# A change to a kernel

A Trainium2 kernel in raw Bass. Each change is traced through the code before it is run; then its result is given, and at the end why.

## The inputs

The reference program's inputs, by name, type and shape:

~~~text
x: float32 [4, 256, 256]
ctx_512: float32 [4, 256, 64]
L0_xattn_W0: float32 [8, 64, 32]
L0_xattn_a_self0: float32 [8, 32]
L0_xattn_a_neigh0: float32 [8, 32]
L0_xattn_b0: float32 [8, 32]
L0_xattn_W1: float32 [8, 256, 32]
L0_xattn_a_self1: float32 [8, 32]
L0_xattn_a_neigh1: float32 [8, 32]
L0_xattn_b1: float32 [8, 32]
L0_ffn_gate_w: float32 [16, 256]
L0_ffn_w_gate: float32 [16, 256, 176]
L0_ffn_w_up: float32 [16, 256, 176]
L0_ffn_w_down: float32 [16, 176, 256]
L0_ffn_sw_gate: float32 [256, 352]
L0_ffn_sw_up: float32 [256, 352]
L0_ffn_sw_down: float32 [352, 256]
L1_xattn_Wq: float32 [2048, 256]
L1_xattn_w_kc_q: float32 [16, 128, 192]
L1_xattn_w_kc_kv: float32 [16, 128, 64]
L1_xattn_W_qr: float32 [16, 192, 64]
L1_xattn_W_kr: float32 [16, 64, 64]
L1_xattn_Wo: float32 [256, 2048]
L1_ffn_w13: float32 [1408, 256]
L1_ffn_w2: float32 [256, 704]
L1_ffn_norm_w: float32 [704]
~~~

## The kernel

This version passes the check below. Parts that the changes do not touch are left out, as marked.

~~~python
from contextlib import ExitStack
import numpy as np
import concourse.bass as bass
from concourse import mybir
F32 = mybir.dt.float32
F16 = mybir.dt.float16
BF16 = mybir.dt.bfloat16
U32 = mybir.dt.uint32
ALU = mybir.AluOpType
ACT = mybir.ActivationFunctionType
AX_X = mybir.AxisListType.X
P = 128
B, S, D = 4, 256, 256
T = B * S
NT = T // P
TB = S // P
KT = D // P
CD = 64
GH, GO = 8, 32
E, TOPK, IE, CAP = 16, 4, 176, 128
IS = 352
AH, AK, AQ, AR = 16, 128, 192, 64
HID = 704
# ... lines 24 to 27 left out
NO_SLOT = 200.0
ZROW = E * CAP
# ... lines 30 to 33 left out
def mix_order():
    at = {0: [("rows", 1)], 1: [("weights", 0)]}
# ... lines 36 to 44 left out
MIX_AT, MIX = mix_order()
def build(nc, a, out):
    ctx = ExitStack()
    with ctx:
        def sb(name, shape, dt=F32):
            return ctx.enter_context(nc.sbuf_tensor(name, shape, dt))
        def sem(name):
            return ctx.enter_context(nc.semaphore(name))
        bank = [ctx.enter_context(nc.psum_tensor(f"bank{i}", [P, 512], F32)) for i in range(8)]
        X = sb("X", [P, NT, D])
        ident = sb("ident", [P, P])
        identh = sb("identh", [P, P], BF16)
        half = sb("half", [P, 2])
        xlnT = sb("xlnT", [P, KT, T])
# ... lines 59 to 62 left out
        xln = sb("xln", [P, TB, D])
# ... lines 64 to 66 left out
        place = [0]
        def at(shape, rows=P, dt=F32):
            n = int(np.prod(shape)) * (1 if dt is F32 else 0.5)
            lo = place[0]
            place[0] += int(n)
            assert place[0] <= 19200, place[0]
            x = work[0:rows, lo:place[0]]
            x = x if dt is F32 else x.bitcast(dt)
            names = "abcd"[:len(shape)]
            return x.rearrange(f"p ({' '.join(names)}) -> p {' '.join(names)}", **dict(zip(names[1:], shape[1:])))
# ... lines 77 to 105 left out
        place[0] = 0
# ... lines 107 to 109 left out
        rep = sb("rep", [P, NT, E + TOPK])
# ... lines 111 to 113 left out
        wgt = sb("wgt", [P, NT, E])
# ... lines 115 to 122 stand in the diff
        idx = sb("idx", [P, NT, TOPK], U32)
        eq = sb("eq", [P, NT, TOPK, E])
        wk = sb("wk", [P, NT, TOPK])
# ... lines 126 to 135 stand in the diff
        wo = arena[:, 4096:8192].rearrange("p (h d) -> p h d", h=AH)
        kcqT = arena[0:96, 8192:12288].rearrange("p (t n) -> p t n", t=2)
        qrT = arena[0:AR, 12288:15360].rearrange("p (h q) -> p h q", h=AH)
        krT = arena[0:AR, 15360:16384].rearrange("p (h c) -> p h c", h=AH)
        kckv = arena[:, 16384:17408].rearrange("p (h c) -> p h c", h=AH)
        xgT = at([KT, E * CAP])
        keyT = xgT[:, 0, 0:T].rearrange("p (b s) -> p b s", b=B)
        zrow = sb("zrow", [1, D])
        sgs = at([512])
        smid = at([3, 512])
# ... lines 146 to 153 left out
        swd = sb("swd", [P, 3, D])
# ... lines 155 to 165 left out
        sind = early[:, 1152:1280].rearrange("p (t c) -> p t c", t=TB)
# ... lines 167 to 175 stand in the diff
        swu = at([KT, IS])
        nwb = arena[:, 4352:4352 + HID]
# ... lines 178 to 185 stand in the diff
        S2 = sb("S2", [P, 2, TB, 2])
# ... lines 187 to 219 left out
        msq = sb("msq", [P, 1])
# ... lines 221 to 226 stand in the diff
        ld_w0 = sem("ld_w0")
# ... lines 228 to 236 left out
        ld_sh = sem("ld_sh")
        ld_w13 = sem("ld_w13")
# ... lines 239 to 241 left out
        st_z = sem("st_z")
# ... lines 243 to 250 left out
        mix_mm = sem("mix_mm")
# ... lines 252 to 267 left out
        rstd_ready = sem("rstd_ready")
        x1_ready = sem("x1_ready")
        xln_ready = sem("xln_ready")
# ... lines 271 to 287 left out
        route_exp_in = sem("route_exp_in")
# ... lines 289 to 297 stand in the diff
        shm_ready = sem("shm_ready")
        shd_mm = sem("shd_mm")
        shd_add = sem("shd_add")
        exg_mm = sem("exg_mm")
# ... lines 302 to 308 left out
        kvT_mm = sem("kvT_mm")
        kvT_ready = sem("kvT_ready")
        kvb_ready = sem("kvb_ready")
        l2_veps = sem("l2_veps")
# ... lines 313 to 322 left out
        en2_ready = sem("en2_ready")
# ... lines 324 to 330 stand in the diff
        x3_ready = sem("x3_ready")
        wsplit_ready = sem("wsplit_ready")
# ... lines 333 to 355 left out
        zero_ready = sem("zero_ready")
        big_ready = sem("big_ready")
        ld_gu = [sem(f"ld_gu{i}") for i in range(NW)]
        ld_dn = [sem(f"ld_dn{i}") for i in range(NW)]
        g_ld = [sem(f"g_ld{i}") for i in range(8)]
        block = ctx.enter_context(nc.Block())
        @block.sync
        def _(sp):
# ... lines 364 to 368 left out
            def load_rows(g):
                sp.dma_start(X[:, g * TB:(g + 1) * TB, :], rows_of[:, g * TB:(g + 1) * TB, :]).then_inc(ld_x[g], 16)
            sp.dma_start(ident[:, :], a["ident"]).then_inc(ld_ident, 16)
# ... lines 372 to 378 left out
            sp.dma_start(iotaf[:, :], a["iota"]).then_inc(ld_const, 16)
# ... lines 380 to 386 left out
            sp.dma_start(swd[0:IS - 2 * P, 2, :], a["swd"][2 * P:IS, :]).then_inc(ld_ffn0, 16)
            sp.dma_start(wq, a["wq"].rearrange("(h k) d -> k h d", k=P)).then_inc(ld_attn, 16)
            sp.dma_start(wo, a["woT"].rearrange("(h k) d -> k h d", k=P)).then_inc(ld_attn, 16)
            sp.dma_start(kcqT, a["kcqT"].rearrange("(t q) n -> q t n", q=96)).then_inc(ld_attn, 16)
# ... lines 391 to 396 stand in the diff
                                 ).then_inc(ld_gu[e % NW], 16)
# ... lines 398 to 400 left out
            sp.wait_ge(agg_mm, 4 * B)
# ... lines 402 to 408 stand in the diff
            sp.dma_start(nwb[:, :], a["nw"].partition_broadcast(P)).then_inc(ld_w13, 16)
            sp.dma_start(w13f, a["w13T"].rearrange("(k p) n -> p k n", p=P)).then_inc(ld_w13, 16)
# ... lines 411 to 419 stand in the diff
                    load_in(e + NW)
                if e >= 2:
                    sp.wait_ge(exo_ready, e - 2 + 1 + 1)
                    sp.dma_start(eout[(e - 2) * CAP:(e - 1) * CAP, :], eoS[:, e % 2, :]).then_inc(st_eout[e % 2], 16)
                    if e - 2 + NW < E:
                        load_down(e - 2 + NW)
            with sp.Fori(0, B) as b:
                for t in range(TB):
                    sp.wait_ge(f_out, b * TB + (t + 1) + 1)
                    sp.dma_start(out[bass.ds(b * S + t * P, P), :], yt[:, t, :]).then_inc(st_out[t], 16)
            sp.wait_ge(st_out[0], 16 * B + 16)
# ... lines 431 to 437 stand in the diff
            pe.sem_inc(et2_mm, 1)
# ... lines 439 to 456 left out
            def mix_turn(what):
                pe.wait_ge(mix_evac, MIX[what] - 1)
# ... lines 459 to 470 left out
            def rows(k):
# ... lines 472 to 547 left out
            def hidden_transposes(k):
# ... lines 549 to 554 left out
                mm.then_inc(mix_mm, 1)
            def ln_transposes(g):
                pe.wait_ge(xln_ready, 2 * g + 2)
                mix_turn(("normed", g))
# ... lines 559 to 565 stand in the diff
            bias_rows()
# ... lines 567 to 657 left out
            for q in range(4):
                pe.wait_ge(nT_evac, q + 1)
                for j in (2 * q, 2 * q + 1):
                    for t in range(2):
                        c = (j % 2 * 2 + t) * P
                        mm = pe.transpose(bank[q][:, c:c + P], nT[:, j, t * P:(t + 1) * P], ident[:, :])
# ... lines 664 to 691 stand in the diff
                    if e >= 3:
                        pe.wait_ge(ext_evac, e - 2)
                    for j in range(2):
                        mm = pe.transpose(bank[2 + g][0:IH, j * CAP:(j + 1) * CAP], midr[:, g, j * IH:(j + 1) * IH],
# ... lines 696 to 706 left out
            def att_ln_transposes(b):
                pe.wait_ge(l2_xln, b * 2 + 2)
                pe.wait_ge(q_evac, b * 8 + 1)
                for k in range(KT):
                    for t in range(TB):
                        c = k * S + t * P
                        mm = pe.transpose(bank[6][:, c:c + P], xln[:, t, k * P:(k + 1) * P], ident[:, :])
                mm.then_inc(l2_T_mm, 1)
            def att_queries(b, j, first=False):
                pe.wait_ge(l2_T_evac, b + 1)
                pe.wait_ge(q_evac, b * 8 + max(j, 1))
                if j % 2 == 1 and not first:
                    pe.wait_ge(x3_ready, b)
                for k in range(KT):
                    mm = pe.matmul(bank[6 + j % 2][:, 0:S], Nw[:, k, j * P:(j + 1) * P], xT3[:, k, :],
                                   start=k == 0, stop=k == 1)
                mm.then_inc(q_mm, 1)
# ... lines 724 to 766 left out
            def kv_transposes(b):
                pe.wait_ge(kvT_ready, 2 * b)
                for t in range(TB):
                    mm = pe.transpose(bank[6][:, t * P:(t + 1) * P],
# ... lines 771 to 807 stand in the diff
                if not first:
# ... lines 809 to 894 left out
        def _(act):
# ... lines 896 to 985 left out
            for q in range(4):
                act.wait_ge(cT_mm, q + 1)
                act.activation(cT[:, 2 * q:2 * q + 2, :].rearrange("p j q -> p (j q)"), bank[q][:, 0:2 * AQ],
                               ACT.Copy).then_inc(cT_evac, 1)
            for q in range(4):
                act.wait_ge(c_mm, q + 1)
                act.activation(cQ[:, 2 * q:2 * q + 2, :, :].rearrange("p j t c -> p (j t c)"),
                               bank[(4, 5, 0, 1)[q]][0:96, :], ACT.Copy).then_inc(c_evac, 1)
            for q in range(2):
                act.wait_ge(dT_mm, q + 1)
                act.activation(dT[:, 4 * q:4 * q + 4, :].rearrange("p j k -> p (j k)"), bank[2 + q][:, :],
                               ACT.Copy).then_inc(dT_evac, 1)
            for q in range(2):
                act.wait_ge(d_mm, q + 1)
                act.activation(dK[:, 4 * q:4 * q + 4, :].rearrange("p j c -> p (j c)"), bank[4 + q][:, :],
                               ACT.Copy).then_inc(d_evac, 1)
            for q in range(4):
                act.wait_ge(nT_mm, q + 1)
                act.activation(nT[:, 2 * q:2 * q + 2, :].rearrange("p j d -> p (j d)"), bank[q][:, :],
                               ACT.Copy).then_inc(nT_evac, 1)
            act.wait_ge(kvr_ready, 1)
            for q in range(4):
                act.wait_ge(p_mm, q + 1)
                act.activation(Pw[:, 2 * q:2 * q + 2, :].rearrange("p j d -> p (j d)"), bank[4 + q % 2][:, :],
                               ACT.Copy).then_inc(p_evac, 1)
            for q in range(4):
                act.wait_ge(n_mm, q + 1)
# ... lines 1013 to 1031 stand in the diff
                    act.activation(eoS[:, e % 2, :], bank[4 + e % 2][:, 0:D], ACT.Copy).then_inc(exo_ready, 1)
            def att_ln_evac(b):
                act.wait_ge(l2_T_mm, b + 1)
                act.wait_ge(q_mm, b * 8 + 1)
                act.activation(xT3[:, :, :].rearrange("p k s -> p (k s)"), bank[6][:, :],
                               ACT.Copy).then_inc(l2_T_evac, 1)
            def att_query_evac(b, j, first=False):
# ... lines 1039 to 1041 left out
                act.activation(qT[:, j, :], bank[6 + j % 2][:, 0:S], ACT.Copy).then_inc(q_evac, 1)
            def att_back_evac(b, j):
                act.wait_ge(et2_mm, b * 16 + (2 * j + 1) + 1)
                act.wait_ge(cx_mm, b * 8 + max(j, 1))
                act.activation(ET2[:, j % 2, 0, :, :].rearrange("p t s -> p (t s)"), bank[2][:, :],
                               ACT.Copy).then_inc(et2_act, 1)
# ... lines 1048 to 1058 left out
            def ff_in_evac(n, g, first=False):
# ... lines 1060 to 1062 left out
                act.activation(q1T[:, g, :], trs[:, 0:KT * P], ACT.Copy).then_inc(f_q1T, 1)
# ... lines 1064 to 1079 left out
            def ff_back_evac(n, g):
                act.wait_ge(f_q2T_mm, n + 1 + 1)
# ... lines 1082 to 1105 stand in the diff
                    att_exp(b, j)
# ... lines 1107 to 1149 left out
        def _(dve):
# ... lines 1151 to 1157 left out
            steps = [0]
            def link(ins, base=0, alone=False):
                steps[0] += 1
                ins.then_inc(dve_step, 1)
                count = base + steps[0]
                if alone:
                    count = dve.to_reg(count)
                    dve.wait_ge(consts_ready, 1)
                dve.wait_ge(dve_step, count)
            def row(b, t):
                return X[:, bass.ds(b * TB + t, 1), :].rearrange("p o d -> p (o d)")
            def layernorm_stats(b, base, veps_sem, keep_at=None):
                stats, var = (mv[:, :, :], veps[:, :]) if keep_at is None else (
                    fstat[:, keep_at, 0:4].rearrange("p (t c) -> p t c", t=TB), fveps[:, keep_at, :])
                for t in range(TB):
                    link(dve.bn_stats(bnst[:, t, :], row(b, t)), base, not isinstance(b, int))
                link(dve.bn_aggr(stats[:, 0, :], bnst[:, 0, :]), base, not isinstance(b, int))
                link(dve.bn_aggr(stats[:, 1, :], bnst[:, 1, :]), base)
                dve.tensor_scalar(var, stats[:, :, 1], LN_EPS, None, ALU.add).then_inc(veps_sem, 1)
            def layernorm_apply(b, base, rstd_sem, count, dst, signal=None):
                dve.wait_ge(rstd_sem, count)
                for t in range(TB):
                    ins = dve.tensor_scalar(dst[:, t, :], row(b, t), mv[:, t, 0:1], rstd[:, t:t + 1],
                                            ALU.subtract, ALU.mult)
                    if signal is None:
                        link(ins, base)
                    else:
                        ins.then_inc(signal, 1)
# ... lines 1186 to 1240 left out
            def normalise_rows(q):
# ... lines 1242 to 1247 left out
                dve.tensor_tensor(Y[:, k % 2, :, c * P:(c + 1) * P].rearrange("p t (h o) -> p t h o", h=4),
                                  both[:, :, 0:P].rearrange("p t (h o) -> p t h o", h=4),
                                  Ri[:, :, :].unsqueeze(3).to_broadcast([P, TB, 4, GO]), ALU.mult).then_inc(y_ready, 1)
            def feat_bias(k):
                dve.wait_ge(mix_mm, MIX["feat", k])
# ... lines 1253 to 1258 left out
            def elu(k):
                dve.wait_ge(y_exp, k + 1)
                dve.scalar_tensor_tensor(Ee[:, k % 2, :, :], Y[:, k % 2, :, :], 0.0, Ee[:, k % 2, :, :], ALU.max,
                                         ALU.subtract).then_inc(h_ready, 1)
                if k == 2 * B - 1:
# ... lines 1264 to 1274 stand in the diff
            dve.wait_ge(abd_zero, 1)
# ... lines 1276 to 1285 left out
            dve.wait_ge(ld_const, 16 * 3)
# ... lines 1287 to 1293 stand in the diff
                    mask_and_largest(2 * s + 1)
# ... lines 1295 to 1312 left out
                if s % (GH // 2) == 2 and (s + 2) // (GH // 2) < B:
                    adjacency((s + 2) // (GH // 2))
                k, h = divmod(s - 10, GH // 2)
                if h == 0 and B <= k < 2 * B:
                    dve.wait_ge(x1_ready, k - B + 1)
# ... lines 1318 to 1329 stand in the diff
            dve.wait_ge(big_ready, 6)
# ... lines 1331 to 1334 left out
            dve.tensor_tensor(prob[:, :, :], Lp[:, :, 0:E], top8[:, :, 4:5].to_broadcast([P, NT, E]),
                              ALU.subtract).then_inc(route_exp_in, 1)
# ... lines 1337 to 1347 left out
            link(dve.tensor_scalar(ssum[:, :], ssum[:, :], 1e-20, None, ALU.add), base)
            link(dve.reciprocal(srec[:, :], ssum[:, :]), base)
            link(dve.tensor_tensor(wgt[:, :, :], wgt[:, :, :], srec[:, :].unsqueeze(2).to_broadcast([P, NT, E]),
                                   ALU.mult), base)
# ... lines 1352 to 1370 stand in the diff
                                   keytop[:, :, 0:TOPK].unsqueeze(3).to_broadcast([P, NT, TOPK, E]),
                                   ALU.is_equal), base)
# ... lines 1373 to 1378 stand in the diff
                    if e >= 3:
                        dve.wait_ge(exd_mm, e - 2 + 1)
                    dve.tensor_copy(midT[:, (e - 1) % 2, :, :].rearrange("p j c -> p (j c)"),
                                    bank[2 + (e - 1) % 2][0:IH, 0:2 * CAP]).then_inc(ext_evac, 1)
                if e < E:
# ... lines 1384 to 1393 stand in the diff
            def att_ln_apply(b):
                dve.wait_ge(l2_rstd, b + 1)
# ... lines 1396 to 1438 stand in the diff
                dve.wait_ge(et2_mm, b * 16 + (2 * j + 2) + 1)
                dve.wait_ge(cx_mm, b * 8 + max(j, 1))
                dve.tensor_copy(ET2[:, j % 2, 1, :, :].rearrange("p t s -> p (t s)"),
                                bank[3][:, :]).then_inc(et2_dve, 1)
            def att_max(b, j, first=False):
                if not first:
                    dve.wait_ge(ex2_ready, b * 32 + (4 * j - 4) + 1)
                for h in range(2):
                    dve.wait_ge(sc_mm, b * 16 + (2 * j + h + 1))
                    dve.tensor_reduce(nmx[:, j % 2, h, :], bank[h][:, :].rearrange("p (t s) -> p t s", t=TB),
                                      AX_X, ALU.max, negate=True).then_inc(mx_ready, 1)
            def att_context_evac(b, j):
                dve.wait_ge(cx_mm, b * 8 + (j + 1) + 1)
                dve.wait_ge(o_mm, b + 1)
                dve.tensor_copy(cxT[:, j, :], bank[4 + j % 2][:, 0:S]).then_inc(cx_evac, 1)
# ... lines 1454 to 1501 left out
            def ff_result(n, b, t):
                dve.wait_ge(f_o_mm, n + 1 + 1)
                dve.wait_ge(st_out[t], b * 16 + 16)
                dve.scalar_tensor_tensor(yt[:, t, :], bank[7][:, 0:D], is2[:, t:t + 1], row(b, t), ALU.mult,
                                         ALU.add).then_inc(f_out, 1)
# ... lines 1507 to 1538 stand in the diff
                att_back_evac(B - 1, j - 2)
                if j < AH // 2:
# ... lines 1541 to 1594 left out
        def _(pool):
# ... lines 1596 to 1602 left out
            def add_rows(k):
# ... lines 1604 to 1609 stand in the diff
                    root((s + 3) // (GH // 2) + 1, veps_ready, rstd_ready)
                k, h = divmod(s - 9, GH // 2)
# ... lines 1612 to 1617 left out
            for b in range(B):
# ... lines 1619 to 1622 left out
                pool.tensor_tensor(d4, k4, cosd[:, :, :], ALU.mult).then_inc(pool_step, 1)
# ... lines 1624 to 1628 left out
                pool.tensor_tensor(d4[:, :, 0:H2], d4[:, :, 0:H2], t4[:, :, 0:H2], ALU.subtract,
                                   ).then_inc(pool_step, 1)
                pool.tensor_tensor(d4[:, :, H2:CD], d4[:, :, H2:CD], t4[:, :, H2:CD], ALU.add,
# ... lines 1632 to 1639 stand in the diff
                pool.tensor_copy(y, w13f).then_inc(w13_part, 1)
# ... lines 1641 to 1657 stand in the diff
                    for h in range(2):
                        pool.tensor_scalar(E2[:, j % 2, t, h, :], E2[:, j % 2, t, h, :],
                                           R2[:, j % 2, h, t:t + 1], 1.0, ALU.mult,
                                           ALU.mult).then_inc(en2_ready, 1)
            normalise(0, 0)
            normalise(0, 1)
            for b in range(B - 1):
# ... lines 1665 to 1672 stand in the diff
                held = pool.to_reg(n + 1 + 1)
                pool.wait_ge(consts_ready, 1)
                pool.wait_ge(f_g_ready, held)
                if not first:
# ... lines 1677 to 1679 left out
                pool.tensor_tensor(weighed[:, :], gated[:, :], nwb[:, :], ALU.mult).then_inc(f_w_ready, 1)
# ... lines 1681 to 1693 left out
def _layouts(inp):
    f = lambda n: np.asarray(inp[n])
    rows = lambda n: f(n).reshape(T, -1)
# ... lines 1697 to 1746 left out
~~~

## The check

Each version is built for the chip and then run in the instruction-level simulator with its race detector on. The run must end, and the outputs must be finite and agree with the reference within bounds. A version can fail by a data race, a semaphore race, a deadlock, NaN or inf, wrong values, a read of memory that it has not written, or a refusal by the build. The simulator fills memory that was never written with NaN and refuses most reads of bytes that still belong to an earlier tile.

## Change 1, to the kernel above

~~~diff
--- before.py
+++ after.py
@@ -115,8 +115,6 @@
         ssum = sb("ssum", [P, NT])
         srec = sb("srec", [P, NT])
         keep = sb("keep", [P, NT, E])
-        slotf = sb("slotf", [P, NT, E])
-        slotv = sb("slotv", [P, NT, E], F16)
         key = sb("key", [P, NT, E])
         rowof = sb("rowof", [P, E])
         keytop = sb("keytop", [P, NT, 8])
@@ -126,10 +124,12 @@
         upper = sb("upper", [P, P], BF16)
         upperf = sb("upperf", [P, P])
         onesb = sb("onesb", [P, P], BF16)
+        xall = sb("xall", [P, NT, D])
         iotaf = sb("iotaf", [P, CAP])
-        iotah = sb("iotah", [P, CAP], F16)
-        xhi = sb("xhi", [P, NT, D], F16)
-        xlo = sb("xlo", [P, NT, D], F16)
+        partno = sb("partno", [P, 1])
+        rowno = sb("rowno", [P, NT, TOPK])
+        aside = sb("aside", [P, NT, TOPK])
+        to_row = sb("to_row", [P, NT, TOPK], U32)
         arena = sb("arena", [P, 17408])
         gath = arena[:, 8192:16384].rearrange("p (j d) -> p j d", j=NT * TOPK)
         wq = arena[:, 0:4096].rearrange("p (h d) -> p h d", h=AH)
@@ -167,9 +167,6 @@
         kvr = sb("kvr", [P, NT, 2, CD])
         w13f = arena[:, 0:KT * 2 * HID].rearrange("p (k n) -> p k n", k=KT)
         w2f = arena[:, 2816:2816 + 6 * D].rearrange("p (k n) -> p k n", k=6)
-        before = place[0]
-        disp = at([NT, E, CAP], dt=F16)
-        place[0] = before
         w13p = at([3, KT, 2 * HID], dt=BF16)
         w2p = at([3, 6, D], dt=BF16)
         swg = at([KT, IS])
@@ -178,8 +175,9 @@
         spare = 4096 + 512 + 3 * 512
         qT = work[:, spare:spare + 2048].rearrange("p (j s) -> p j s", j=AH // 2)
         E2 = work[:, spare + 2048:spare + 4096].rearrange("p (f t h s) -> p f t h s", f=2, t=TB, h=2)
-        ET2 = arena[:, 12288:14336].rearrange("p (f h t s) -> p f h t s", f=2, h=2, t=TB)
-        cxT = arena[:, 14336:16384].rearrange("p (j s) -> p j s", j=AH // 2)
+        ET2 = xall[:, :, :].rearrange("p t d -> p (t d)").rearrange("p (f h t s) -> p f h t s", f=2, h=2, t=TB)
+        cxT = xgT[:, 1, :].rearrange("p (j s) -> p j s", j=AH // 2)
+        slots = arena[:, 8192:8192 + E * D].rearrange("p (e d) -> p e d", e=E)
         xT3 = arena[:, 16384:16896].rearrange("p (k s) -> p k s", k=KT)
         kvb = sb("kvb", [P, TB, CD])
         nmx = sb("nmx", [P, 2, TB, 2])
@@ -221,6 +219,7 @@
         rms = sb("rms", [P, 1])
         unround = sb("unround", [P, 1])
         eout = nc.dram_tensor("eout", (ZROW + 1, D), F32, kind="Internal").ap()
+        xrows = nc.dram_tensor("xrows", (ZROW + 1 + T * TOPK, D), F32, kind="Internal").ap()
         ld_x = [sem(f"ld_x{g}") for g in range(B)]
         ld_ctxT = sem("ld_ctxT")
         ld_wrow = sem("ld_wrow")
@@ -289,9 +288,10 @@
         route_exp = sem("route_exp")
         sel_ready = sem("sel_ready")
         rank_mm = sem("rank_mm")
-        disp_ready = sem("disp_ready")
-        disp_mm = sem("disp_mm")
-        disp_evac = sem("disp_evac")
+        st_rows = sem("st_rows")
+        ld_slots = [sem(f"ld_slots{i}") for i in range(2)]
+        slot_mm = sem("slot_mm")
+        slot_evac = sem("slot_evac")
         idx_ready = sem("idx_ready")
         shg_mm = sem("shg_mm")
         shs_ready = sem("shs_ready")
@@ -324,7 +324,6 @@
         et2_mm = sem("et2_mm")
         et2_act = sem("et2_act")
         et2_dve = sem("et2_dve")
-        combined = sem("combined")
         cx_mm = sem("cx_mm")
         cx_evac = sem("cx_evac")
         o_mm = sem("o_mm")
@@ -391,6 +390,9 @@
             sp.dma_start(qrT, a["qrT"].rearrange("r (h q) -> r h q", h=AH)).then_inc(ld_attn, 16)
             sp.dma_start(krT, a["krT"].rearrange("r (h c) -> r h c", h=AH)).then_inc(ld_attn, 16)
             sp.dma_start(kckv, a["kckv"].rearrange("k (h c) -> k h c", h=AH)).then_inc(ld_attn, 16)
+            sp.wait_ge(zero_ready, 2)
+            sp.dma_start(xrows[0:ZROW, :].rearrange("(e p) d -> p e d", p=P),
+                         xln[:, 0, :].unsqueeze(1).to_broadcast([P, E, D])).then_inc(st_z, 16)
             def load_in(e):
                 for i, n in enumerate(("wg", "wu")):
                     sp.dma_start(wgu[:, e % NW, :, i * IE:(i + 1) * IE], a[n][e, :, :].rearrange("(k p) n -> p k n", p=P),
@@ -402,7 +404,8 @@
             for e in range(NW):
                 load_in(e)
                 load_down(e)
-            sp.wait_ge(zero_ready, 1)
+            sp.dma_start(swg[:, :, :], a["swg"].rearrange("(k p) n -> p k n", p=P)).then_inc(ld_sh, 16)
+            sp.dma_start(swu[:, :, :], a["swu"].rearrange("(k p) n -> p k n", p=P)).then_inc(ld_sh, 16)
             sp.dma_start(eout[ZROW:ZROW + 1, :], zrow[:, :]).then_inc(st_z, 16)
             sp.wait_ge(n_evac, 4)
             sp.wait_ge(p_evac, 4)
@@ -411,9 +414,11 @@
             sp.dma_start(w2f[:, 0:5, :], a["w2T"][0:5 * P, :].rearrange("(k p) n -> p k n", p=P),
                          ).then_inc(ld_w13, 16)
             sp.dma_start(w2f[0:HID - 5 * P, 5, :], a["w2T"][5 * P:HID, :]).then_inc(ld_w13, 16)
-            sp.wait_ge(disp_mm, 8)
-            sp.dma_start(swg[:, :, :], a["swg"].rearrange("(k p) n -> p k n", p=P)).then_inc(ld_sh, 16)
-            sp.dma_start(swu[:, :, :], a["swu"].rearrange("(k p) n -> p k n", p=P)).then_inc(ld_sh, 16)
+            sp.wait_ge(st_rows, 16 * NT * TOPK)
+            for i in range(2):
+                sp.dma_start(slots[:, 8 * i:8 * i + 8, :],
+                             xrows[8 * i * CAP:(8 * i + 8) * CAP, :].rearrange("(e p) d -> p e d", p=P),
+                             ).then_inc(ld_slots[i], 16)
             for e in range(E + 2):
                 if e + NW < E:
                     sp.wait_ge(exg_mm, e + 1)
@@ -431,7 +436,7 @@
             sp.wait_ge(st_out[1], 16 * B + 16)
             sp.wait_ge(st_eout[0], 16 * (E // 2) + 16)
             sp.wait_ge(st_eout[1], 16 * (E // 2) + 16)
-            sp.wait_ge(st_z, 16)
+            sp.wait_ge(st_z, 32)
         @block.tensor
         def _(pe):
             pe.sem_inc(q_mm, 1)
@@ -559,7 +564,7 @@
                 for k in range(KT):
                     for t in range(TB):
                         c = k * S + t * P
-                        mm = pe.transpose(bank[5][:, c:c + P], xln[:, t, k * P:(k + 1) * P], ident[:, :])
+                        mm = pe.transpose(bank[5][:, c:c + P], xall[:, g * TB + t, k * P:(k + 1) * P], ident[:, :])
                 mm.then_inc(mix_mm, 1)
             rows(0)
             feat(0)
@@ -664,28 +669,52 @@
                 mm.then_inc(n_mm, 1)
             pe.wait_ge(n_evac, 4)
             pe.wait_ge(p_evac, 4)
-            n = 0
-            for g in range(4):
-                pe.wait_ge(disp_ready, (g + 1) * NT)
+            pe.wait_ge(ld_sh, 32)
+            def shared_in(c, i):
+                n = 3 * c + i
+                m = min(P, IS - i * P)
+                pe.wait_ge(shm_ready, max(n - 1, 0))
+                for wt, bk in ((swg, 0), (swu, 2)):
+                    for k in range(KT):
+                        mm = pe.matmul(bank[bk + n % 2][0:m, :], wt[:, k, i * P:i * P + m],
+                                       xlnT[:, k, c * 512:(c + 1) * 512], start=k == 0, stop=k == 1)
+                mm.then_inc(shg_mm, 1)
+            def shared_out(c):
+                pe.wait_ge(shm_ready, 3 * c + 3)
+                for t in range(4):
+                    pe.wait_ge(shd_add, max(c * 4 + t - 1, 0))
+                    for i in range(3):
+                        m = min(P, IS - i * P)
+                        mm = pe.matmul(bank[4 + t % 2][:, 0:D], smid[0:m, i, t * P:(t + 1) * P], swd[0:m, i, :],
+                                       start=i == 0, stop=i == 2)
+                    mm.then_inc(shd_mm, 1)
+            for i in range(3):
+                shared_in(0, i)
+            shared_out(0)
+            def slot_transposes(p):
+                pe.wait_ge(ld_slots[p // 4], 16)
+                if p >= 2:
+                    pe.wait_ge(slot_evac, p - 1)
                 for k in range(KT):
-                    pe.wait_ge(disp_evac, max(n - 1, 0))
-                    for t in range(NT):
-                        for i, part in enumerate((xhi, xlo)):
-                            mm = pe.matmul(bank[n % 2][:, :], part[:, t, k * P:(k + 1) * P],
-                                           disp[:, t, 4 * g:4 * g + 4, :].rearrange("p e s -> p (e s)"),
-                                           start=t == 0 and i == 0, stop=t == NT - 1 and i == 1)
-                    mm.then_inc(disp_mm, 1)
-                    n += 1
-            pe.wait_ge(disp_evac, 8)
+                    for i in range(2):
+                        c = (2 * k + i) * P
+                        mm = pe.transpose(bank[6 + p % 2][:, c:c + P], slots[:, 2 * p + i, k * P:(k + 1) * P], ident[:, :])
+                mm.then_inc(slot_mm, 1)
+            slot_transposes(0)
+            slot_transposes(1)
+            pe.wait_ge(shd_add, 4)
             for e in range(E + 2):
                 if e < E:
                     pe.wait_ge(ld_gu[e % NW], 32 * (e // NW + 1))
+                    pe.wait_ge(slot_evac, e // 2 + 1)
                     if e >= 2:
                         pe.wait_ge(exm_ready, e - 1 + 1)
                     for k in range(KT):
                         mm = pe.matmul(bank[e % 2][:, 0:2 * IE], xgT[:, k, e * CAP:(e + 1) * CAP],
                                        wgu[:, e % NW, k, :], start=k == 0, stop=k == 1)
                     mm.then_inc(exg_mm, 1)
+                    if e % 2 == 1 and e // 2 + 2 < E // 2:
+                        slot_transposes(e // 2 + 2)
                 if 1 <= e <= E:
                     g = (e - 1) % 2
                     pe.wait_ge(exm_ready, e + 1)
@@ -771,37 +800,17 @@
                                       kvr[:, b * TB + t, :, :].rearrange("p a c -> p (a c)"), ident[:, :])
                 mm.then_inc(kvT_mm, 1)
             pe.wait_ge(kvr_ready, 1)
-            pe.wait_ge(ld_sh, 32)
             pe.wait_ge(exm_ready, E + 1)
             pe.wait_ge(exo_ready, E + 1)
-            n = 0
-            for c in range(2):
-                for i in range(3):
-                    m = min(P, IS - i * P)
-                    pe.wait_ge(shm_ready, max(n - 1, 0))
-                    for wt, bk in ((swg, 0), (swu, 2)):
-                        for k in range(KT):
-                            mm = pe.matmul(bank[bk + n % 2][0:m, :], wt[:, k, i * P:i * P + m],
-                                           xlnT[:, k, c * 512:(c + 1) * 512], start=k == 0, stop=k == 1)
-                    mm.then_inc(shg_mm, 1)
-                    if n < B:
-                        kv_transposes(n)
-                    n += 1
-                if c == 1:
-                    pe.wait_ge(kvT_ready, 2 * B)
-                    att_ln_transposes(0)
-                pe.wait_ge(shm_ready, n)
-                for t in range(4):
-                    pe.wait_ge(shd_add, max(c * 4 + t - 1, 0))
-                    for i in range(3):
-                        m = min(P, IS - i * P)
-                        mm = pe.matmul(bank[4 + t % 2][:, 0:D], smid[0:m, i, t * P:(t + 1) * P], swd[0:m, i, :],
-                                       start=i == 0, stop=i == 2)
-                    mm.then_inc(shd_mm, 1)
-                    if c == 1:
-                        att_queries(0, 2 * t, first=True)
-                        att_queries(0, 2 * t + 1, first=True)
-            pe.wait_ge(shd_add, NT)
+            for i in range(3):
+                shared_in(1, i)
+                kv_transposes(i)
+            shared_out(1)
+            kv_transposes(B - 1)
+            pe.wait_ge(kvT_ready, 2 * B)
+            att_ln_transposes(0)
+            for j in range(AH // 2):
+                att_queries(0, j, first=True)
             trs = bank[6][:, :].bitcast(BF16)
             def ff_in_transposes(n, g, first=False):
                 pe.wait_ge(f_q1, n + 1)
@@ -1013,19 +1022,32 @@
                 src = bank[q][:, :].rearrange("p (j t c) -> p t j c", j=2, t=2)
                 dst = Nw[:, :, q * 4 * CD:(q + 1) * 4 * CD].rearrange("p t (j c) -> p t j c", j=2)
                 act.activation(dst, src, ACT.Copy).then_inc(n_evac, 1)
-            for n in range(0, 8, 2):
-                act.wait_ge(disp_mm, n + 1)
-                act.activation(xgT[:, 0, n // 2 * 512:(n // 2 + 1) * 512], bank[n % 2][:, :],
-                               ACT.Copy).then_inc(disp_evac, 1)
-                act.wait_ge(disp_mm, n + 2)
-                act.activation(xgT[:, 1, n // 2 * 512:(n // 2 + 1) * 512], bank[1][:, :],
-                               ACT.Copy).then_inc(disp_evac, 1)
+            def shared_silu(c, i):
+                n = 3 * c + i
+                m = min(P, IS - i * P)
+                act.wait_ge(shg_mm, n + 1)
+                act.wait_ge(shm_ready, n)
+                act.activation(sgs[0:m, :], bank[n % 2][0:m, :], ACT.Silu).then_inc(shs_ready, 1)
+            def slot_columns(p):
+                act.wait_ge(slot_mm, p + 1)
+                act.activation(xgT[:, :, 2 * p * CAP:(2 * p + 2) * CAP],
+                               bank[6 + p % 2][:, :].rearrange("p (k c) -> p k c", k=KT), ACT.Copy,
+                               ).then_inc(slot_evac, 1)
+            def key_columns(b):
+                act.wait_ge(kvT_mm, b + 1)
+                act.activation(keyT[:, b, :], bank[6][:, 0:S], ACT.Copy).then_inc(kvT_ready, 2)
+            for i in range(3):
+                shared_silu(0, i)
+            slot_columns(0)
+            slot_columns(1)
             for e in range(E + 2):
                 if e < E:
                     act.wait_ge(exg_mm, e + 1)
                     if e >= 2:
                         act.wait_ge(ext_mm, e - 1)
                     act.activation(midr[:, e % 2, :], bank[e % 2][:, 0:IE], ACT.Silu).then_inc(exs_ready, 1)
+                    if e % 2 == 1 and e // 2 + 2 < E // 2:
+                        slot_columns(e // 2 + 2)
                 if e >= 2:
                     act.wait_ge(exd_mm, e - 1 + 1)
                     act.wait_ge(st_eout[e % 2], (e - 2) // 2 * 16 + 16)
@@ -1082,24 +1104,15 @@
                 act.activation(q2T[:, g, 0:5 * P], trs[:, 0:5 * P], ACT.Copy).then_inc(act_step, 1)
                 act.activation(q2T[0:HID - 5 * P, g, 5 * P:6 * P], trs[0:HID - 5 * P, 5 * P:6 * P],
                                ACT.Copy).then_inc(f_q2T, 1)
-            act.wait_ge(zero_ready, 2)
-            n = 0
-            for c in range(2):
-                for i in range(3):
-                    m = min(P, IS - i * P)
-                    act.wait_ge(shg_mm, n + 1)
-                    act.wait_ge(shm_ready, n)
-                    act.activation(sgs[0:m, :], bank[n % 2][0:m, :], ACT.Silu).then_inc(shs_ready, 1)
-                    if n < B:
-                        act.wait_ge(kvT_mm, n + 1)
-                        act.activation(keyT[:, n, :], bank[6][:, 0:S], ACT.Copy).then_inc(kvT_ready, 2)
-                    n += 1
+            for i in range(3):
+                shared_silu(1, i)
+                key_columns(i)
+            key_columns(B - 1)
             att_ln_evac(0)
             for j in range(AH // 2):
                 att_query_evac(0, j, first=True)
             att_exp(0, 0, first=True)
             att_exp(0, 1, first=True)
-            act.wait_ge(combined, 1)
             for b in range(B - 1):
                 for j in range(2, AH // 2):
                     att_back_evac(b, j - 2)
@@ -1264,11 +1277,6 @@
                     dve.wait_ge(h_ready, k + 1)
                     xb = X[:, (B - 1) * TB:B * TB, :]
                     dve.tensor_tensor(xb, xb, Ee[:, k % 2, :, :], ALU.add).then_inc(x1_ready, 1)
-            def keep_rows(g):
-                xh = xhi[:, g * TB:(g + 1) * TB, :]
-                dve.wait_ge(xln_ready, 2 * g + 2)
-                link(dve.tensor_copy(xh, xln[:, :, :]))
-                link(dve.tensor_tensor(xlo[:, g * TB:(g + 1) * TB, :], xln[:, :, :], xh, ALU.subtract))
             dve.memset(abd[:, :, :, :], 0.0).then_inc(abd_zero, 1)
             row_places()
             dve.engine_nop().then_inc(pick_ready, 1)
@@ -1287,7 +1295,11 @@
             dve.wait_ge(ld_ident, 16)
             dve.tensor_copy(identh[:, :], ident[:, :]).then_inc(big_ready, 1)
             dve.tensor_copy(upper[:, :], upperf[:, :]).then_inc(big_ready, 1)
-            dve.tensor_copy(iotah[:, :], iotaf[:, :]).then_inc(big_ready, 1)
+            own = xln[:, 1, 0:CAP]
+            link(dve.scalar_tensor_tensor(own, iotaf[:, :], 1.0, ident[:, :], ALU.add, ALU.mult))
+            link(dve.tensor_reduce(partno[:, :], own, AX_X, ALU.add))
+            link(dve.tensor_scalar(rowno[:, :, :], iotaf[:, 0:NT * TOPK].rearrange("p (t k) -> p t k", t=NT), float(P),
+                                   partno[:, 0:1], ALU.mult, ALU.add))
             for s in range(PAIRS + TAIL):
                 if s < PAIRS:
                     mask_and_largest(2 * s)
@@ -1318,12 +1330,8 @@
                     layernorm_stats(k - B, 0, veps_ready)
                 k, h = divmod(s - 11, GH // 2)
                 if h == 0 and B <= k < 2 * B:
-                    if k > B:
-                        dve.wait_ge(mix_mm, MIX["normed", k - B - 1])
-                    layernorm_apply(k - B, 0, rstd_ready, B + k - B + 1, xln, xln_ready)
-                k, h = divmod(s - 12, GH // 2)
-                if h == 0 and B <= k < 2 * B:
-                    keep_rows(k - B)
+                    layernorm_apply(k - B, 0, rstd_ready, B + k - B + 1, xall[:, (k - B) * TB:(k - B + 1) * TB, :],
+                                    xln_ready)
             dve.wait_ge(mix_mm, len(MIX))
             base = steps[0]
             steps[0] = 0
@@ -1352,19 +1360,16 @@
             dve.wait_ge(rank_mm, 1)
             rank = bank[6][:, 0:NT * E].rearrange("p (t e) -> p t e", t=NT)
             link(dve.scalar_tensor_tensor(keep[:, :, :], rank, float(CAP), sel[:, :, :], ALU.is_lt, ALU.mult), base)
-            link(dve.scalar_tensor_tensor(slotf[:, :, :], rank, NO_SLOT, keep[:, :, :], ALU.subtract, ALU.mult), base)
-            link(dve.tensor_scalar(slotv[:, :, :], slotf[:, :, :], NO_SLOT, None, ALU.add), base)
-            for g in range(4):
-                for t in range(NT):
-                    dve.tensor_tensor(disp[:, t, 4 * g:4 * g + 4, :],
-                                      iotah[:, :].unsqueeze(1).to_broadcast([P, 4, CAP]),
-                                      slotv[:, t, 4 * g:4 * g + 4].unsqueeze(2).to_broadcast([P, 4, CAP]),
-                                      ALU.is_equal).then_inc(disp_ready, 1)
             link(dve.tensor_tensor(key[:, :, :], rowof[:, :].unsqueeze(1).to_broadcast([P, NT, E]), rank,
                                    ALU.subtract), base)
             link(dve.tensor_tensor(key[:, :, :], key[:, :, :], keep[:, :, :], ALU.mult), base)
             for t in range(NT):
                 link(dve.max(keytop[:, t, :], key[:, t, :]), base)
+            link(dve.scalar_tensor_tensor(aside[:, :, :], keytop[:, :, 0:TOPK], 0.0, rowno[:, :, :], ALU.is_equal,
+                                          ALU.mult), base)
+            link(dve.scalar_tensor_tensor(aside[:, :, :], keytop[:, :, 0:TOPK], -1.0, aside[:, :, :], ALU.mult,
+                                          ALU.add), base)
+            dve.tensor_scalar(to_row[:, :, :], aside[:, :, :], float(ZROW), None, ALU.add).then_inc(idx_ready, 1)
             dve.tensor_scalar(idx[:, :, :], keytop[:, :, 0:TOPK], -1.0, float(ZROW), ALU.mult,
                               ALU.add).then_inc(idx_ready, 1)
             link(dve.tensor_tensor(eq[:, :, :, :], key[:, :, :].unsqueeze(2).to_broadcast([P, NT, TOPK, E]),
@@ -1373,6 +1378,29 @@
             link(dve.tensor_tensor(eq[:, :, :, :], eq[:, :, :, :],
                                    wgt[:, :, :].unsqueeze(2).to_broadcast([P, NT, TOPK, E]), ALU.mult), base)
             link(dve.tensor_reduce(wk[:, :, :], eq[:, :, :, :], AX_X, ALU.add), base)
+            def shared_mid(c, i):
+                n = 3 * c + i
+                rows = min(P, IS - i * P)
+                dve.wait_ge(shs_ready, n + 1)
+                dve.wait_ge(shd_mm, c * 4)
+                dve.tensor_tensor(smid[0:rows, i, :], sgs[0:rows, :], bank[2 + n % 2][0:rows, :],
+                                  ALU.mult).then_inc(shm_ready, 1)
+            def shared_add(t):
+                dve.wait_ge(shd_mm, t + 1)
+                dve.tensor_tensor(X[:, t, :], X[:, t, :], bank[4 + t % 2][:, 0:D],
+                                  ALU.add).then_inc(shd_add, 1)
+            def split_w2(k):
+                rows = min(P, HID - k * P)
+                x = w2f[0:rows, k, :]
+                for part in range(3):
+                    y = w2p[0:rows, part, k, :]
+                    link(dve.tensor_copy(y, x), base)
+                    if part < 2:
+                        link(dve.tensor_tensor(x, x, y, ALU.subtract), base)
+            for i in range(3):
+                shared_mid(0, i)
+            for t in range(4):
+                shared_add(t)
             for e in range(E + 1):
                 if e >= 1:
                     dve.wait_ge(ext_mm, e)
@@ -1384,10 +1412,13 @@
                     dve.wait_ge(exs_ready, e + 1)
                     dve.tensor_tensor(midr[:, e % 2, :], midr[:, e % 2, :], bank[e % 2][:, IE:2 * IE], ALU.mult,
                                       ).then_inc(exm_ready, 1)
-            dve.wait_ge(exg_mm, E)
-            dve.engine_nop().then_inc(zero_ready, 1)
+                if e in (4, 6, 8, 10, 12, 14):
+                    dve.wait_ge(ld_w13, 16 * 4)
+                    split_w2((e - 4) // 2)
+            dve.engine_nop().then_inc(wsplit_ready, 1)
             def combine(t):
                 dve.wait_ge(g_ld[t], 16 * TOPK)
+                dve.wait_ge(shd_add, t + 1)
                 for k in range(TOPK):
                     link(dve.scalar_tensor_tensor(X[:, t, :], gath[:, t * TOPK + k, :], wk[:, t, k:k + 1],
                                                   X[:, t, :], ALU.mult, ALU.add), base)
@@ -1396,43 +1427,24 @@
                 for t in range(TB):
                     dve.tensor_scalar(xln[:, t, :], row(b, t), mv[:, t, 0:1], rstd[:, t:t + 1], ALU.subtract,
                                       ALU.mult).then_inc(l2_xln, 1)
-            def split_w2(k):
-                rows = min(P, HID - k * P)
-                x = w2f[0:rows, k, :]
-                for part in range(3):
-                    y = w2p[0:rows, part, k, :]
-                    link(dve.tensor_copy(y, x), base)
-                    if part < 2:
-                        link(dve.tensor_tensor(x, x, y, ALU.subtract), base)
-            dve.wait_ge(ld_w13, 16 * 4)
+            def merge(g, i):
+                t, k = g * TB + i // TOPK, i % TOPK
+                dve.wait_ge(g_ld[i], (16 * TOPK if i < 4 else 0) + 16 * (g - 1))
+                link(dve.scalar_tensor_tensor(X[:, t, :], gath[:, t * TOPK + k, :], wk[:, t, k:k + 1],
+                                              X[:, t, :], ALU.mult, ALU.add), base)
             dve.wait_ge(st_eout[0], 16 * (E // 2) + 16)
             dve.wait_ge(st_eout[1], 16 * (E // 2) + 16)
-            n = 0
-            for c in range(2):
-                for i in range(3):
-                    rows = min(P, IS - i * P)
-                    dve.wait_ge(shs_ready, n + 1)
-                    dve.wait_ge(shd_mm, c * 4)
-                    dve.tensor_tensor(smid[0:rows, i, :], sgs[0:rows, :], bank[2 + n % 2][0:rows, :],
-                                      ALU.mult).then_inc(shm_ready, 1)
-                    if n == 5:
-                        att_ln_apply(0)
-                    split_w2(n)
-                    if i > 0:
-                        combine(c * 2 + (i - 1))
-                    n += 1
-                for t in range(4):
-                    dve.wait_ge(shd_mm, c * 4 + t + 1)
-                    dve.tensor_tensor(X[:, c * 4 + t, :], X[:, c * 4 + t, :], bank[4 + t % 2][:, 0:D],
-                                      ALU.add).then_inc(shd_add, 1)
-                    if c == 1:
-                        dve.wait_ge(shd_add, NT - 3 + t)
-                        combine(4 + t)
-                if c == 0:
-                    dve.wait_ge(shd_add, 4)
-                    layernorm_stats(0, base, l2_veps)
-            dve.engine_nop().then_inc(wsplit_ready, 1)
-            dve.engine_nop().then_inc(combined, 1)
+            for i in range(3):
+                shared_mid(1, i)
+            combine(0)
+            shared_add(4)
+            shared_add(5)
+            combine(1)
+            layernorm_stats(0, base, l2_veps)
+            shared_add(6)
+            shared_add(7)
+            att_ln_apply(0)
+            dve.wait_ge(shd_add, NT)
             def att_keys(b):
                 dve.tensor_copy(kvb[:, :, :], kvr[:, bass.ds(b * TB, TB), 0, :]).then_inc(kvb_ready, 1)
             def att_back_evac(b, j):
@@ -1507,32 +1519,35 @@
             att_keys(0)
             att_max(0, 0, first=True)
             att_inverse(0, 0, first=True)
+            combine(2)
             att_max(0, 1, first=True)
             att_inverse(0, 1, first=True)
-            base += steps[0]
-            ATT_STEPS = 4
+            combine(3)
             for b in range(B - 1):
-                base2 = b * ATT_STEPS + base
-                steps[0] = 0
                 for j in range(2, AH // 2):
                     att_back_evac(b, j - 2)
                     att_max(b, j)
                     att_context_evac(b, j - 2)
                     if j == 2:
-                        layernorm_stats(b + 1, base2, l2_veps)
+                        if b > 0:
+                            merge(b + 1, 7)
+                        layernorm_stats(b + 1, base, l2_veps)
                     if j == 3:
                         dve.wait_ge(l2_T_mm, b + 1)
                         att_ln_apply(b + 1)
                     att_inverse(b, j)
+                    if j > 2 and b + 2 < B:
+                        merge(b + 2, j - 3)
                 for j in range(2):
                     att_back_evac(b, j + 6)
                     att_max(b + 1, j)
                     att_context_evac(b, j + 6)
                     att_inverse(b + 1, j)
+                    if b + 2 < B:
+                        merge(b + 2, j + 5)
                 att_keys(b + 1)
                 att_add(b)
-                assert steps[0] == ATT_STEPS, steps[0]
-            base += (B - 1) * ATT_STEPS
+            base += steps[0]
             steps[0] = 0
             dve.wait_ge(x3_ready, B)
             for j in range(2, AH // 2 + 2):
@@ -1604,6 +1619,7 @@
                 pool.wait_ge(h_ready, k + 1)
                 xb = X[:, (k - B) * TB:(k - B + 1) * TB, :]
                 pool.tensor_tensor(xb, xb, Ee[:, k % 2, :, :], ALU.add).then_inc(x1_ready, 1)
+            pool.memset(xln[:, 0, :], 0.0).then_inc(zero_ready, 1)
             root(1, veps_ready, rstd_ready)
             for s in range(PAIRS + TAIL):
                 if s % (GH // 2) == 1 and (s + 3) // (GH // 2) < B:
@@ -1632,8 +1648,14 @@
                                    ).then_inc(pool_step, 1)
             pool.wait_ge(pool_step, 5 * B)
             pool.tensor_copy(kvr[:, :, 1, :], kvr[:, :, 0, :]).then_inc(kvr_ready, 1)
+            pool.wait_ge(idx_ready, 1)
+            pool.wait_ge(st_z, 32)
+            for t in range(NT):
+                for k in range(TOPK):
+                    pool.indirect_dma_start(out=xrows[:, :],
+                                            out_offset=bass.IndirectOffsetOnAxis(ap=to_row[:, t, k:k + 1], axis=0),
+                                            in_=xall[:, t, :], in_offset=None).then_inc(st_rows, 16)
             pool.wait_ge(ld_w13, 16 * 4)
-            pool.wait_ge(disp_mm, 8)
             for part in range(3):
                 y = w13p[:, part, :, :]
                 pool.wait_ge(pool_step, 5 * B + part)
@@ -1641,17 +1663,22 @@
                 pool.wait_ge(w13_part, part + 1)
                 if part < 2:
                     pool.tensor_tensor(w13f, w13f, y, ALU.subtract).then_inc(pool_step, 1)
-            pool.wait_ge(idx_ready, 1)
+            def fetch(t, k, signal):
+                pool.indirect_dma_start(out=gath[:, t * TOPK + k, :], out_offset=None, in_=eout[:, :],
+                                        in_offset=bass.IndirectOffsetOnAxis(ap=idx[:, t, k:k + 1], axis=0),
+                                        ).then_inc(signal, 16)
+            def fetch_later(g, i):
+                if i < 4 or g > 2:
+                    pool.wait_ge(g_ld[i], (16 * TOPK if i < 4 else 0) + 16 * (g - 2))
+                fetch(g * TB + i // TOPK, i % TOPK, g_ld[i])
+            pool.wait_ge(idx_ready, 2)
             pool.wait_ge(st_eout[0], 16 * (E // 2) + 16)
             pool.wait_ge(st_eout[1], 16 * (E // 2) + 16)
-            pool.wait_ge(st_z, 16)
-            for t in range(NT):
-                if t == 6:
+            for t in range(4):
+                for k in range(TOPK):
+                    fetch(t, k, g_ld[t])
+                if t == 2:
                     root(1, l2_veps, l2_rstd)
-                for k in range(TOPK):
-                    pool.indirect_dma_start(out=gath[:, t * TOPK + k, :], out_offset=None, in_=eout[:, :],
-                                            in_offset=bass.IndirectOffsetOnAxis(ap=idx[:, t, k:k + 1], axis=0),
-                                            ).then_inc(g_ld[t], 16)
             def normalise(b, j):
                 pool.wait_ge(ri2_ready, b * 8 + (j + 1) + 1)
                 for t in range(TB):
@@ -1665,8 +1692,12 @@
                 root(b + 2, l2_veps, l2_rstd)
                 for j in range(2, AH // 2):
                     normalise(b, j)
+                    if b + 2 < B:
+                        fetch_later(b + 2, j - 2)
                 for j in range(2):
                     normalise(b + 1, j)
+                    if b + 2 < B:
+                        fetch_later(b + 2, j + 6)
             def ff_root(b):
                 root(b + 1, f_veps, f_rstd, fveps[:, b, :], fstat[:, b, 4:6])
             def ff_weigh(n, first=False):
~~~

### Trace

1. Hunks in order.
- Buffers: `slotf`, `slotv`, `iotah`, `xhi`, `xlo` and `disp` go. `xall`, `partno`, `rowno`, `aside` and `to_row` come. `ET2` moves onto `xall`, `cxT` onto `xgT[:, 1]`, and `slots` onto arena 8192..12287. DRAM `xrows` is new.
- Semaphores: `disp_*` and `combined` go. `st_rows`, `ld_slots`, `slot_mm` and `slot_evac` come.
- sync: it zeroes `xrows`, loads `swg` and `swu` earlier, and loads `slots`. The `st_z` total becomes 32.
- tensor: `ln_transposes` reads `xall`. Shared half 0 and the slot transposes (banks 6, 7) precede or join the experts. Shared half 1 follows them.
- scalar: matching evacuations. The waits on `zero_ready` 2 and `combined` go.
- vector: `keep_rows` and the `iotah` cast go. `rowno` and `to_row` are added, `split_w2` moves into the expert loop, and `merge` is added.
- pool: memset of `xln[:, 0]`, 32 scatters, later fetches.

2. Space. Per partition, `slotf` 512, `slotv` 256, `iotah` 256 and `xhi` + `xlo` 8192 bytes leave. `xall` 8192, `partno` 4 and three of 128 arrive. The sum falls.

3. Are scatter rows unique and inside `xrows`? `own` = (iota + 1) * ident sums to p + 1, so `rowno` = 128n + p + 1 with n in 0..31, giving 1..4096. A kept entry goes to 2048 - key; a dropped one (key 0) goes to 2048 + 1..4096. The last index is 6144, and the tensor has 2048 + 1 + 4096 = 6145 rows. No duplicate arises inside a DMA, which the Trainium skill's DMA page asks of scatters.

4. Zeroing against scatter. sync waits `zero_ready` 2, which needs the pool memset plus one more increment. That other increment is in left-out lines; the former `sp.wait_ge(zero_ready, 1)` implies it exists before the removed vector nop. Pool waits `st_z` 32, both DMAs in full, before scattering. sync waits `st_rows` 16 * 32 = 512 before reading `xrows`, so all scatters have landed.

5. `idx_ready`: `to_row` gives 1 and `idx` gives 2, both on vector. Scatter waits 1 and fetch waits 2. Each reads its own table.

6. Slot path. Pair p=0: slots 0 and 1 go to bank 6 columns (2k+i)*128, then to `xgT[:, k, 0:256]`, correct layout. Expert 0 waits `slot_evac` 1, and expert 15 waits 8. Transposes for p=2 are issued after expert 1 with `slot_evac` 1, so bank 6 is free. p=7 is issued after e=11 with `slot_evac` 6. Scalar evacuates in the same order. The rank in bank 6 is read before `idx_ready`, hence before `ld_slots`.

7. Shared half 0. n=0,1,2 use banks 0/2, 1/3, 0/2; n=2 waits `shm_ready` 1. `shared_out(0)` waits 3, and t=2 waits `shd_add` 1. Experts start after `shd_add` 4, so banks 4 and 5 are drained. Half 1: n=5 waits `shm_ready` 4, supplied by vector before `combine(0)`. Its outputs wait `shd_add` 3, 4, 5, 6, which vector's adds 2..5 supply without a cycle.

8. Does removing `combined` expose memory? `ET2` covers `xall`, whose last readers are the scatters, finished before `ld_slots`. `cxT` covers `xgT[:, 1]`, last read by expert matmuls, finished before `exo_ready`. `slots` shares arena with `gath` t=0..3, written only after both `st_eout` totals. Later rows of `gath` occupy 12288..16383, now free of `ET2` and `cxT`.

9. Late fetches. b=0 issues g=2, i=0..5 then 6, 7; vector merges i=0..4, 5, 6 and then i=7 at b=1, j=2, before stats of 2. b=1 does g=3 likewise, ending at b=2, j=2. Waits for i=0 are 80 then 96; for i=7, 16 then 32. Pool waits 80 before the g=3 fetch, so no increment is shared ambiguously. `root(3)` needs stats(2), which needs fetch (2,7), issued at the end of b=0. No cycle.

10. Step counts. `ATT_STEPS` goes with `base2`. Every iteration is Python-unrolled, so `base + steps[0]` keeps rising, and the tail adds `steps[0]` once. The counts agree.

11. `split_w2` runs at e=4,6,...,14 for k=0..5 after `ld_w13` 64. sync issues those four loads before it waits `st_rows`. No loop of waits forms.

12. Removed vector line: `dve.tensor_copy(iotah[:, :], iotaf[:, :]).then_inc(big_ready, 1)`. What waits on that increment? The untouched line after the main loop is `dve.wait_ge(big_ready, 6)`. The three replacement instructions use `link`, which increments only `dve_step`. No added line increments `big_ready`. Visible increments drop from three (`identh`, `upper`, `iotah`) to two (`identh`, `upper`).

13. Was there a spare seventh increment? The rest lie in left-out lines and cannot be counted. Vector waits for 6 on its own engine just before routing, and of the three printed casts only `iotah` has a visible vector reader, the removed `disp` comparison. This fits a wait for the complete total of 6. With five left, vector stops there: `route_exp_in`, `sel_ready` and `idx_ready` never come, pool stays at `idx_ready` 1, sync at `n_evac` 4, and tensor at the rank work.

14. Earlier `swg`/`swu` load: it follows `agg_mm` 4*B but no longer `disp_mm` 8. Whether early work buffers still live there is in left-out lines. The 32 concurrent scatters name all of `xrows` but touch distinct rows.

15. Weighing. The data paths, bank reuse and late-fetch counts close. The ranked suspicion is the unreplaced `big_ready` increment against the unchanged wait for 6, met on every schedule if the old total was exact. Behind it come the early shared-weight load and the scatter overlap, which are only possible. The forecast is a hang at that wait, with real uncertainty because the other increments are not printed.

Verdict before the run: it deadlocks (chance of passing: 42 in 100).

### Result

The version passed the check. It also gave the right result on a Trainium2 chip.

## Why change 1 passed

A near version failed with a data race:

~~~text
RaceCondition: Single-core race (core 0)
WRITE(xrows) without proper synchronization with prior op WRITE(xrows) that updates st_rows to 112, but this WRITE only waited on st_rows >= 0. Both are SDMA packets (numbered per (queue, engine) ring, over the whole run, in the order their producers registered them): prior is packet #6 on SWDGE queue 0 (qPoolDynamic) engine 8; current is packet #7 on SWDGE queue 0 (qPoolDynamic) engine 8: same ring (engine 8), but no packet from #6 up to (not including) #7 carries DMB or WB, and a bit on the later packet itself orders nothing before it. Remedy: DMB or WB on the earlier packet (or one between  [cut]
[cut]
~~~

From that version to this one:

~~~diff
--- before.py
+++ after.py
@@ -128,4 +128,5 @@
         iotaf = sb("iotaf", [P, CAP])
         partno = sb("partno", [P, 1])
+        rowno = sb("rowno", [P, NT, TOPK])
         aside = sb("aside", [P, NT, TOPK])
         to_row = sb("to_row", [P, NT, TOPK], U32)
@@ -219,5 +220,5 @@
         unround = sb("unround", [P, 1])
         eout = nc.dram_tensor("eout", (ZROW + 1, D), F32, kind="Internal").ap()
-        xrows = nc.dram_tensor("xrows", (ZROW + 1 + P, D), F32, kind="Internal").ap()
+        xrows = nc.dram_tensor("xrows", (ZROW + 1 + T * TOPK, D), F32, kind="Internal").ap()
         ld_x = [sem(f"ld_x{g}") for g in range(B)]
         ld_ctxT = sem("ld_ctxT")
@@ -1295,6 +1296,9 @@
             dve.tensor_copy(identh[:, :], ident[:, :]).then_inc(big_ready, 1)
             dve.tensor_copy(upper[:, :], upperf[:, :]).then_inc(big_ready, 1)
-            link(dve.scalar_tensor_tensor(iotaf[:, :], iotaf[:, :], 1.0, ident[:, :], ALU.add, ALU.mult))
-            link(dve.tensor_reduce(partno[:, :], iotaf[:, :], AX_X, ALU.add))
+            own = xln[:, 1, 0:CAP]
+            link(dve.scalar_tensor_tensor(own, iotaf[:, :], 1.0, ident[:, :], ALU.add, ALU.mult))
+            link(dve.tensor_reduce(partno[:, :], own, AX_X, ALU.add))
+            link(dve.tensor_scalar(rowno[:, :, :], iotaf[:, 0:NT * TOPK].rearrange("p (t k) -> p t k", t=NT), float(P),
+                                   partno[:, 0:1], ALU.mult, ALU.add))
             for s in range(PAIRS + TAIL):
                 if s < PAIRS:
@@ -1362,5 +1366,6 @@
             for t in range(NT):
                 link(dve.max(keytop[:, t, :], key[:, t, :]), base)
-            link(dve.tensor_scalar(aside[:, :, :], keytop[:, :, 0:TOPK], 0.0, partno[:, 0:1], ALU.is_equal, ALU.mult), base)
+            link(dve.scalar_tensor_tensor(aside[:, :, :], keytop[:, :, 0:TOPK], 0.0, rowno[:, :, :], ALU.is_equal,
+                                          ALU.mult), base)
             link(dve.scalar_tensor_tensor(aside[:, :, :], keytop[:, :, 0:TOPK], -1.0, aside[:, :, :], ALU.mult,
                                           ALU.add), base)
~~~

The easiest place to break was the destination of dropped choices. The 32 scatters are issued with no wait between them. The Trainium skill's DMA page says DMAs through one engine and queue are not ordered, so safety here comes from distinct rows.

`rowno` is `iotaf` times `float(P)` plus `partno`: 128n + p + 1, or 1 to 4096. A dropped choice (`keytop` 0) therefore has its own row, 2049 to 6144. `ZROW + 1 + T * TOPK` gives 6145 rows. Kept choices use `2048 - key`; their separation depends partly on left-out rank code, and the clean run supports it.

The near version put `partno[:, 0:1]` in `aside`, with only `ZROW + 1 + P` rows. Every dropped choice of partition p, for any t and k, went to row 2049 + p. The message reports two unordered writes of `xrows`. `st_rows` 112 is 16 * 7, the seventh scatter (t=1, k=2); the later one is likely t=1, k=3. The printed loads read only rows below `ZROW`, so that collision would probably not change a result; the near version on a chip is not run.

Writing `own` in `xln[:, 1, 0:CAP]` also keeps `iotaf` intact for `rowno` and stays off the zero source `xln[:, 0, :]`.

The trace in hindsight. Step 13 went wrong. It turned "This fits a wait for the complete total of 6" into a forecast of a hang. Step 12 correctly found that a `big_ready` increment left with `iotah`, but `dve.wait_ge(big_ready, 6)` is only a lower bound. Exactly six increments before the change was assumed, from which casts had visible vector readers, and that says nothing about a count. The printed code showed two remaining increments and no total, so it supported an open question and no deadlock. The run shows that six are still reached.

Step 4 met the same kind of gap at `zero_ready` and reasoned better: the old `sp.wait_ge(zero_ready, 1)` implied another increment, and the new memset gives the second.

Step 3 had the right row range but tested duplicates only inside one DMA. The near version's fault lay between DMAs, which step 14 covered only with "touch distinct rows", without linking it to `rowno`. The other recounted numbers hold: 512 for `st_rows`, 6145 rows, and 80, 96, 16 and 32 for the late fetches.

To carry over. When scatters are issued without waits between them, check that destination rows differ across all of them, rows for discarded entries included. A removed increment proves a hang only when the full count before the wait is known.
